# A change to a kernel

A Trainium2 kernel in raw Bass. Each change is traced through the code before it is run; then its result is given, and at the end why.

## The inputs

From the reference program:

~~~python
kernel_name = 'mk_flamingo_gated_d2_seqx_r4_fdd3f1'
~~~

The reference program's inputs, by name, type and shape:

~~~text
x: float32 [32, 128, 256]
ctx_1024: float32 [32, 128, 256]
mask_BxS2_ik0: int32 [32, 128]
g_xattn: float32 [2]
g_ffn: float32 [2]
L0_xattn_Wq: float32 [256, 256]
L0_xattn_bq: float32 [256]
L0_xattn_Wk: float32 [256, 256]
L0_xattn_bk: float32 [256]
L0_xattn_Wv: float32 [256, 256]
L0_xattn_bv: float32 [256]
L0_xattn_Wo: float32 [256, 256]
L0_xattn_bo: float32 [256]
L0_ffn_Wr: float32 [256, 8]
L0_ffn_br: float32 [8]
L0_ffn_W_up: float32 [4, 256, 682]
L0_ffn_b_up: float32 [4, 682]
L0_ffn_W_down: float32 [8, 682, 256]
L0_ffn_b_down: float32 [8, 256]
L1_xattn_w_sim: float32 [768]
L1_xattn_b_sim: float32 [1]
L1_xattn_W_qv: float32 [1024, 256]
L1_xattn_b_qv: float32 [256]
L1_ffn_wg: float32 [256, 8]
L1_ffn_W: float32 [8, 256, 256]
L1_ffn_b: float32 [8, 256]
~~~

## The kernel

This version passes the check below. Parts that the changes do not touch are left out, as marked.

~~~python
import numpy as np
import concourse.bass as bass
from concourse import mybir
from contextlib import ExitStack
F32 = mybir.dt.float32
BF16 = mybir.dt.bfloat16
I32 = mybir.dt.int32
ALU = mybir.AluOpType
ACT = mybir.ActivationFunctionType
AX = mybir.AxisListType
REDUCE_MAX = bass.bass_isa.ReduceOp.max
P = 128
BATCHES, SEQ, D = 32, 128, 256
TOKENS = BATCHES * SEQ
QUAD = 4
QT = QUAD * P
QUADS = TOKENS // QT
HALVES = D // P
HEADS, HD = 16, 16
EXPERTS = 8
CAP = TOKENS // EXPERTS
FFN = 682
# ... lines 23 to 39 left out
def setup(nc, S, T):
    with ExitStack() as ctx:
# ... lines 42 to 50 left out
        def _(sp):
# ... lines 52 to 60 left out
        def _(pool):
# ... lines 62 to 72 left out
        def _(dve):
# ... lines 74 to 76 left out
        def _(act):
            act.wait_ge(loaded, 48)
            nc.scalar.activation(S["tanh_g"][:], gates[:], ACT.Tanh).then_inc(tanhed, 1)
def project_qkv(nc, S, T):
    with ExitStack() as ctx:
        sb = lambda n, s, d=F32: ctx.enter_context(nc.sbuf_tensor(n, s, d))
# ... lines 83 to 115 left out
        def _(sp):
# ... lines 117 to 122 left out
            def store(q, par):
                sp.wait_ge(lo_s, 4 * q + 4)
                for j, name in enumerate(("qparts", "kparts")):
# ... lines 126 to 131 left out
            for i, w in enumerate(("Wq", "Wk", "Wv")):
                sp.dma_start((wq, wk, wv)[i][:], T[w].rearrange("(h p) n -> p h n", p=P)).then_inc(weights, 16)
            for j in range(2):
                sp.dma_start(bias_v[:, j, :], T["bv"].partition_broadcast(P)).then_inc(weights, 16)
                sp.dma_start(bias_qk[:, j, :], T[("bq", "bk")[j]].rearrange("(h p) -> p h", p=P), allow_slow_non_contiguous=True).then_inc(weights, 16)
            load(1, 1, True)
            with sp.Fori(0, QUADS // 2 - 1) as pair:
                for par in range(2):
                    load(pair * 2 + (par + 2), par, False)
                    store(pair * 2 + par, par)
# ... lines 142 to 147 left out
        def _(pool):
# ... lines 149 to 154 left out
        def _(dve):
# ... lines 156 to 204 left out
            with dve.Fori(1, QUADS // 2 - 1) as pair:
                for par in range(2):
                    quad(pair * 2 + par, par, False, False)
                    statistics(pair * 2 + (par + 2), par, pair * 16 + 32)
# ... lines 209 to 211 left out
        def _(act):
            def quad(q, par, first):
# ... lines 214 to 218 left out
                for h in range(HALVES):
# ... lines 220 to 222 left out
                    nc.scalar.activation(parts[par][:, 0, h, 0, :], ps_q[h][:], ACT.Identity,
                                         bias=bias_qk[:, 0, h:h + 1]).then_inc(hi_s, 1)
                for h in range(HALVES):
                    act.wait_ge(k_ps, q + 1)
                    nc.scalar.activation(parts[par][:, 1, h, 0, :], ps_k[h][:], ACT.Identity,
                                         bias=bias_qk[:, 1, h:h + 1]).then_inc(hi_s, 1)
# ... lines 229 to 231 left out
            with act.Fori(1, QUADS // 2) as pair:
                for par in range(2):
                    quad(pair * 2 + par, par, False)
        @block.tensor
        def _(pe):
# ... lines 237 to 274 left out
            with pe.Fori(1, QUADS // 2) as pair:
                for par in range(2):
                    quad(pair * 2 + par, par, pair * 16 + 16, False)
# ... lines 278 to 304 left out
def attention(nc, S, T):
    ROWS, SHIFTED, HALF = 3 * HD + 1, 3 * HD + 3, 64
    PAIRS = HEADS // 2
    with ExitStack() as ctx:
        sb = lambda n, s, d=F32: ctx.enter_context(nc.sbuf_tensor(n, s, d))
        sem = ctx.enter_context(Semaphores(nc)).new
        ident, ident_b = S["ident"], S["ident_b"]
        wo, wr = sb("wo", [P, HALVES, D]), sb("wr", [P, HALVES, EXPERTS])
        bo, br = sb("bo", [P, D]), sb("br", [P, EXPERTS])
# ... lines 314 to 329 left out
        x1, xn = ([sb(f"b_{n}_{i}", [P, 2, D]) for i in range(2)] for n in ("x1", "xn"))
# ... lines 331 to 333 left out
        ps = [ctx.enter_context(nc.psum_tensor(f"pb{i}", [P, 512], F32)) for i in range(8)]
# ... lines 335 to 337 left out
        ps_lg, ps_key = ps_ctxT[:, 0:EXPERTS], ps_ctxT[:, 0:2 * BATCHES]
# ... lines 339 to 356 left out
        FIRST, END = -3, TILES + 3
        of_tile = lambda t: slice(t % QUAD * P, (t % QUAD + 1) * P)
        of_quad = lambda q: slice(q * QUAD, (q + 1) * QUAD)
# ... lines 360 to 363 left out
        def _(sp):
            def load_stacks(q, halves=(0, 1)):
                if q >= 3:
                    sp.wait_ge(st_ps, 2 * QUAD * (q - 2))
                toks = slice(q * QT, (q + 1) * QT)
                for half in halves:
                    at = half * HALF
                    heads = lambda name, part: T[name][part, half * P:(half + 1) * P, toks].rearrange("(h r) t -> r h t", r=HD)
                    for i in range(2):
                        sp.dma_start(qs[q % 3][at + i * HD:at + (i + 1) * HD, :, :], heads("qparts", 0)).then_inc(q_in[q % 3], 16)
                    sp.dma_start(qs[q % 3][at + 2 * HD:at + 3 * HD, :, :], heads("qparts", 1)).then_inc(q_in[q % 3], 16)
                    for i, part in enumerate((0, 1, 0)):
                        sp.dma_start(ks[q % 3][at + i * HD:at + (i + 1) * HD, :, :], heads("kparts", part)).then_inc(k_in[q % 3], 16)
                    sp.dma_start(ks[q % 3][at + 3 * HD:at + ROWS, :, :], T["mask_row"][toks].unsqueeze(0).unsqueeze(0).broadcast_to(
# ... lines 378 to 426 left out
        def _(pool):
# ... lines 428 to 472 left out
        def _(dve):
# ... lines 474 to 547 left out
        def _(act):
# ... lines 549 to 561 left out
            def exponentials(t, u):
# ... lines 563 to 565 left out
                for b in range(2):
                    A.activation(probs[2 * u + b][:], ps_st[b][:].rearrange("p (h q) -> p h q", h=4), ACT.Exp,
                                 bias=key_cols[:, 1, t:t + 1], scale=key_cols[:, 0, t:t + 1]).then_inc(exp_s, 1)
# ... lines 569 to 595 left out
        def _(pe):
# ... lines 597 to 701 left out
ROW0 = D + EXPERTS
# ... lines 703 to 705 left out
SEG = P // EXPERTS
TOK_T = TOKENS // P
def running_count(nc, mask, tri, ones, ps):
    nc.tensor.matmul(ps[:, 0:EXPERTS * TOK_T], tri[:], mask, start=True, stop=True)
    return nc.tensor.matmul(ps[:, EXPERTS * TOK_T:], ones[:], mask, start=True, stop=True)
def route_top_k(nc, S, T):
    E, TT, N = EXPERTS, TOK_T, EXPERTS * TOK_T
    with ExitStack() as ctx:
        sb = lambda n, s, d=F32: ctx.enter_context(nc.sbuf_tensor(n, s, d))
# ... lines 715 to 746 left out
        ps = [ctx.enter_context(nc.psum_tensor(f"pc{i}", [P, 512], F32)) for i in range(5)]
        ps_k, ps_n, ps_t, ps_c, ps_i = ps
# ... lines 749 to 759 left out
        def _(sp):
# ... lines 761 to 767 left out
        def _(pool):
# ... lines 769 to 792 left out
        def _(act):
# ... lines 794 to 804 left out
        def _(dve):
# ... lines 806 to 828 left out
            with dve.Fori(0, ROUNDS // UNROLL) as r:
                for u in range(UNROLL):
# ... lines 831 to 841 left out
                    V.tensor_scalar(reached[:], ps_n[:, 0:3], CAP - 0.5, None, ALU.is_ge, ALU.add,
# ... lines 843 to 850 left out
            V.tensor_copy(thr_b[:], ps_t[:, 0:E]).then_inc(thrb_s, 1)
# ... lines 852 to 866 left out
            V.tensor_reduce(n_above[:], ps_t[:, N:2 * N].rearrange("p (e t) -> p e t", e=E), AX.X, ALU.add).then_inc(red_s, 1)
            ranks(ps_c, 0)
            dve.wait_ge(red_s, 1)
            V.tensor_tensor(rank[:], rank[:], n_above[:].unsqueeze(2).broadcast_to([P, E, TT]), ALU.add).then_inc(early_s, 1)
            dve.wait_ge(early_s, 1)
            V.scalar_tensor_tensor(early[:].rearrange("p e t -> p (e t)"), rank[:].rearrange("p e t -> p (e t)"), CAP - 0.5,
                                   equal[:].rearrange("p e t -> p (e t)"), ALU.is_lt, ALU.mult).then_inc(mix_s, 1)
            dve.wait_ge(mix_s, 1)
            V.tensor_tensor(chosen[:], early[:], above[:], ALU.add).then_inc(ch_s, 1)
            dve.wait_ge(cnt2_s, 1)
            ranks(ps_i, 1)
            V.tensor_scalar(rank[:], rank[:], 2.0 * TOKENS, None, ALU.add).then_inc(pos_s, 1)
            dve.wait_ge(pos_s, 1)
            V.scalar_tensor_tensor(pos_i[:].rearrange("p e t -> p (e t)"), chosen[:].rearrange("p e t -> p (e t)"), -2.0 * TOKENS,
                                   rank[:].rearrange("p e t -> p (e t)"), ALU.mult, ALU.add).then_inc(posi_s, 1)
            dve.wait_ge(posi_s, 1)
            V.tensor_scalar(dig_i[:, 0], pos_i[:], 4, None, ALU.logical_shift_right).then_inc(dg_s, 1)
            V.tensor_scalar(dig_i[:, 1], pos_i[:], 15, None, ALU.bitwise_and).then_inc(dg_s, 1)
            dve.wait_ge(dg_s, 2)
            V.tensor_copy(dig[:], dig_i[:]).then_inc(dgb_s, 1)
            dve.wait_ge(dgb_s, 1)
            for e in range(E):
                par = e % 2
                if e >= 2:
                    dve.wait_ge(idx_ps, e - 1)
                    dve.wait_ge(hott_s, e - 1)
                    dve.wait_ge(hotv_s, e - 1)
                V.tensor_tensor(hot_b[par][:], ramp[:, 0:16].unsqueeze(1).broadcast_to([P, TT, 16]),
                                dig[:, 1, e, :].unsqueeze(2).broadcast_to([P, TT, 16]), ALU.is_equal).then_inc(hotb_s, 1)
                V.tensor_tensor(hot_a[par][:], ramp[:].unsqueeze(1).broadcast_to([P, TT, 32]),
                                dig[:, 0, e, :].unsqueeze(2).broadcast_to([P, TT, 32]), ALU.is_equal).then_inc(hot_s, 1)
            dve.wait_ge(idx_ps, E)
            V.tensor_copy(idx_b[:].rearrange("a g e v c -> a e v g c"),
                          ps_n[0:32, 0:E * 32].rearrange("a (e v g c) -> a e v g c", e=E, v=2, g=4)).then_inc(idxf_s, 1)
            dve.wait_ge(spr_ps, 1)
            V.tensor_copy(idx_f[:], ps_c[:, 0:E * 8].rearrange("p (e v c) -> p e v c", e=E, v=2)).then_inc(idxi_s, 1)
            dve.wait_ge(idxi_s, 1)
            V.scalar_tensor_tensor(S["idx"][:], idx_f[:, :, 1, :], float(P), idx_f[:, :, 0, :], ALU.mult, ALU.add)
        @block.tensor
        def _(pe):
            pe.wait_ge(sc_s, 1)
            for j in range(2):
                ins = nc.tensor.transpose(ps_k[:, j * P:(j + 1) * P], score[:, j * SEG:(j + 1) * SEG, :].rearrange("p t e -> p (t e)"),
                                          S["ident"][:])
            ins.then_inc(keyT_s, 1)
            pe.wait_ge(bit_s, 8)
            with pe.Fori(0, ROUNDS) as i:
                pe.wait_ge(cntb_s, i + 1)
                nc.tensor.matmul(ps_n[:, 0:3], same[:], count[:], start=True, stop=True).then_inc(tot_s, 1)
            pe.wait_ge(row_s, 1)
            nc.tensor.transpose(ps_t[:, 0:E], thr_row[:], S["ident"][0:E, 0:E]).then_inc(thrT_s, 1)
            pe.wait_ge(cmp_s, 2)
            pe.wait_ge(tab_s, 5)
            pe.wait_ge(thrb_s, 1)
            flat = lambda m: m[:].rearrange("p e t -> p (e t)")
            nc.tensor.matmul(ps_t[:, N:2 * N], S["ones_b"][:], flat(above), start=True, stop=True)
            running_count(nc, flat(equal), S["before"], S["ones_b"], ps_c).then_inc(cnt1_s, 1)
            pe.wait_ge(ch_s, 1)
            running_count(nc, flat(chosen), S["before"], S["ones_b"], ps_i).then_inc(cnt2_s, 1)
            for e in range(E):
                pe.wait_ge(hot_s, e + 1)
                pe.wait_ge(hotv_s, e + 1)
                pe.wait_ge(hott_s, e + 1)
                for t in range(TT):
                    ins = nc.tensor.matmul(ps_n[0:32, e * 32:(e + 1) * 32], hot_a[e % 2][:, t, :],
                                           hot_v[e % 2][:, t].rearrange("p v b -> p (v b)"), start=(t == 0), stop=(t == TT - 1))
                ins.then_inc(idx_ps, 1)
            pe.wait_ge(idxf_s, 1)
            pe.wait_ge(sel_s, 2)
            for g in range(4):
                ins = nc.tensor.matmul(ps_c[:, 0:E * 8], spread[:, g, :], idx_b[:, g].rearrange("a e v c -> a (e v c)"),
                                       start=(g == 0), stop=(g == 3))
            ins.then_inc(spr_ps, 1)
def expert_choice_ffn(nc, S, T):
    MT = -(-FFN // P)
    LAST = FFN - (MT - 1) * P
    ST = CAP // P
    with ExitStack() as ctx:
        sb = lambda n, s, d=F32: ctx.enter_context(nc.sbuf_tensor(n, s, d))
        two = lambda n, s, d=F32: [sb(f"{n}{i}", s, d) for i in range(2)]
        sem = ctx.enter_context(Semaphores(nc)).new
        ident = S["ident"]
# ... lines 949 to 955 stand in the diff
        rows_in = [[sem(f"pd_rows{i}_{c}") for c in range(ST)] for i in range(2)]
        up_in, b_in, dn_in = ([sem(f"pd_{n}{i}") for i in range(2)] for n in ("up", "b_in", "dn"))
# ... lines 958 to 965 stand in the diff
                i = g % 2
                if g >= 2:
# ... lines 968 to 985 stand in the diff
            for e in range(1, EXPERTS):
                expert(e)
                if e % 2 and e // 2 + 2 < EXPERTS // 2:
                    group(e // 2 + 2)
        @block.gpsimd
        def _(pool):
            def gather(e):
                if e >= 2:
                    pool.wait_ge(t_ps, e - 1)
                    pool.wait_ge(gate_s, e - 1)
                for c in range(ST):
                    pool.indirect_dma_start(
# ... lines 998 to 1006 stand in the diff
                        in_=y[e % 2][:, c, :], in_offset=None, compute_op=ALU.add).then_inc(added, 16)
            gather(0)
            gather(1)
            for e in range(EXPERTS):
                if e + 2 < EXPERTS:
                    gather(e + 2)
                add(e)
            pool.wait_ge(added, EXPERTS * 16 * ST)
        @block.vector
        def _(dve):
            for i in range(2):
                nc.vector.memset(mid[i][MT - 1][:], 1.0).then_inc(one_s, 1)
            def prepare(e):
                i = e % 2
                dve.wait_ge(t_ps, e + 1)
                if e >= 2:
                    dve.wait_ge(u_ps, (e - 1) * MT)
                nc.vector.tensor_copy(gT[i][:, 1, :], ps_t[1][:]).then_inc(gT_s, 1)
                for c in range(ST):
                    dve.wait_ge(rows_in[i][c], 16 * (e // 2 + 1))
                if e >= 2:
                    dve.wait_ge(y_s, (e - 1) * ST)
                nc.vector.tensor_scalar(gate[i][:], rows[i][:, :, D + e], S["tanh_g"][:, 2:3], None, ALU.mult).then_inc(gate_s, 1)
            prepare(0)
            for e in range(EXPERTS):
# ... lines 1032 to 1040 stand in the diff
        def _(act):
            act.wait_ge(one_s, 2)
            for e in range(EXPERTS):
                i = e % 2
                act.wait_ge(t_ps, e + 1)
# ... lines 1046 to 1063 stand in the diff
                        ins = nc.tensor.transpose(ps_t[h][:, c * P:(c + 1) * P], rows[e % 2][:, c, h * P:(h + 1) * P], ident[:])
                ins.then_inc(t_ps, 1)
            def up(e):
                pe.wait_ge(up_in[e // 2 % 2], 16 * (e // 4 + 1))
                pe.wait_ge(gT_s, (e + 1) * 2)
# ... lines 1069 to 1090 stand in the diff
                if e + 1 < EXPERTS:
                    turn(e + 1)
                down(e)
ROW1 = D + 4
DROPPED = 2 * TOKENS
def deep_steps(engine, emit, head, tail):
    for k in range(-head, 8):
        emit(Step(0, k))
    with engine.Fori(2, TILES // 4 - 1) as base:
        for k in range(4):
            emit(Step(base, k))
    for k in range(4 + tail):
        emit(Step(TILES // 4 - 1, k))
def bidirectional_attention(nc, S, T):
    E = EXPERTS
    with ExitStack() as ctx:
        sb = lambda n, s, d=F32: ctx.enter_context(nc.sbuf_tensor(n, s, d))
        two = lambda n, s, d=F32: [sb(f"{n}{i}", s, d) for i in range(2)]
        sem = ctx.enter_context(Semaphores(nc)).new
        ident = S["ident"]
        w_f = sb("w_f", [P, 4, HALVES, D])
        w_sim = sb("w_sim", [P, 3, HALVES])
        w1_row, b_sim = sb("w1_row", [P, D]), sb("b_sim", [P, 1])
        b_qv = sb("b_qv", [P, D])
        wg, wg_mid = sb("wg", [P, HALVES, E]), sb("wg_mid", [P, HALVES, E])
        ones = sb("d_ones", [P, P])
        x_in = [sb(f"dx_in{i}", [P, QUAD, D]) for i in range(3)]
        c_in = [sb(f"dc_in{i}", [P, QUAD, D]) for i in range(3)]
        stats, stats4 = sb("d_stats", [P, QUAD, 6]), sb("d_stats4", [P, QUAD, 6])
        moments, moments4 = two("d_moments", [P, QUAD, 2]), two("d_moments4", [P, QUAD, 2])
        vareps, vareps4 = sb("d_vareps", [P, QUAD]), sb("d_vareps4", [P, QUAD])
        rstd, shift = two("d_rstd", [P, QUAD]), two("d_shift", [P, QUAD])
        enc = two("enc", [P, QUAD, D])
        prod = sb("d_prod", [P, QUAD, D])
        s1 = two("d_s1", [P, QUAD])
        encT = two("encT", [P, HALVES, QT])
        encW, cT = sb("encW", [P, HALVES, QT]), sb("d_cT", [P, HALVES, QT])
        neg_max, row_sum, inv = two("d_neg_max", [P, QUAD]), two("d_row_sum", [P, QUAD]), sb("d_inv", [P, QUAD])
        a_w, a_n, aT = two("a_w", [P, QUAD, P]), sb("a_n", [P, QUAD, P]), sb("d_aT", [P, QUAD, P])
        v = sb("d_v", [P, QUAD])
        v_top, v_sum, v_inv = sb("d_v_top", [QUAD, 1]), sb("d_v_sum", [QUAD, 1]), sb("d_v_inv", [QUAD, 1])
        v_exp, v_row = sb("d_v_exp", [QUAD, P]), sb("d_v_row", [QUAD, P])
        batt, hc_col = sb("d_batt", [P, QUAD]), sb("d_hc_col", [P, QUAD, HALVES])
        hqT, ehqT = two("hqT", [P, HALVES, QT]), two("ehqT", [P, HALVES, QT])
        w_c = two("d_w_c", [P, QUAD, HALVES, D])
        xb = two("dxb", [P, QUAD, D])
        x3T = sb("d_x3T", [P, HALVES, QT])
        rows = sb("d_rows", [P, TILES, ROW1])
        lgs = sb("r_lgs", [P, QUAD, E])
        prob, first = sb("r_prob", [P, QUAD, E]), sb("r_first", [P, QUAD, E])
        rev_i, rev = sb("r_rev_i", [P, QUAD, E], I32), sb("r_rev", [P, QUAD, E])
        base_i, base = sb("r_base_i", [P, QUAD, E], I32), sb("r_base", [P, QUAD, E])
        tok_i = sb("r_tok_i", [P, TILES], I32)
        tmax, tsum, gate, best = (sb("r_" + n, [P, QUAD]) for n in ("tmax", "tsum", "gate", "best"))
        chosen = sb("r_chosen", [P, QUAD, E], BF16)
        seen = sb("r_seen", [P, E])
        rank, kept, place = sb("r_rank", [P, QUAD, E]), sb("r_kept", [P, QUAD, E]), sb("r_place", [P, QUAD, E])
        slot = sb("r_slot", [P, QUAD])
        dest = sb("r_dest", [P, TILES, 1], I32)
        ps = [ctx.enter_context(nc.psum_tensor(f"pe{i}", [P, 512], F32)) for i in range(8)]
        ps_e, ps_c, ps_s, ps_o, ps_m = ps[0:2], ps[2:4], ps[4], ps[5:7], ps[7]
        ps_x3, ps_hq, ps_cnt = ps_e, ps_c, ps_o[1]
        wf_s, w_s, thb_s, tab_s, mid_ps, mid_s = (sem("pe_" + n) for n in ("wf", "w", "thb", "tab", "mid_ps", "mid"))
        x_in_s, c_in_s = [sem(f"pe_xin{i}") for i in range(3)], [sem(f"pe_cin{i}") for i in range(3)]
        (st_s, mom_s, ve_s, rstd_s, shift_s, enc_s, prod_s, s1_s, te_ps, tc_ps, encT_s, cT_s, encW_s, sim_ps, max_s, exp_s, inv_s,
         an_s, at_ps, aT_s, v_s, vt_ps, vtop_s, vexp_s, vinv_s, vrow_s, batt_ps, batt_s, hc_ps, hcol_s, wc_s, hq_ps, hqT_s, ehqT_s,
         xb_s, out_ps, x3_s, st4_s, mom4_s, ve4_s, rstd4_s, x3_ps, x3T_s, lg_ps, lgs_s, stored_s) = (sem("pe_" + n) for n in (
            "st", "mom", "ve", "rstd", "shift", "enc", "prod", "s1", "te_ps", "tc_ps", "encT", "cT", "encW", "sim_ps", "max", "exp",
            "inv", "an", "at_ps", "aT", "v", "vt_ps", "vtop", "vexp", "vinv", "vrow", "batt_ps", "batt", "hc_ps", "hcol", "wc", "hq_ps",
            "hqT", "ehqT", "xb", "out_ps", "x3", "st4", "mom4", "ve4", "rstd4", "x3_ps", "x3T", "lg_ps", "lgs", "stored"))
        sub_s, pexp_s, chosen_s, cnt_ps, counted_s, slot_s, dest_s, sent_s, chain, put_chain = (sem("pr_" + n) for n in (
            "sub", "exp", "chosen", "cnt_ps", "counted", "slot", "dest", "sent", "chain", "put_chain"))
        block = ctx.enter_context(nc.Block())
        x_t = T["resid"].rearrange("(t p) d -> p t d", p=P)
        c_t = T["ctx"].rearrange("(t p) d -> p t d", p=P)
        out_t = T["out"].rearrange("(t p) d -> p t d", p=P)
        FIRST, LAST = -2, QUADS + 3
        is_quad = lambda q: 0 <= q < QUADS
        tiles_of = lambda q: slice(q * QUAD, (q + 1) * QUAD)
        over_d = lambda m: m.unsqueeze(1).broadcast_to([P, QUAD, D])
        dma16 = lambda q: 16 * (q // 3 + 1)
        @block.sync
        def _(sp):
# ... lines 1174 to 1185 left out
            sp.dma_start(w_sim[:], T["w_sim"].rearrange("(w h p) -> p w h", p=P, h=HALVES), allow_slow_non_contiguous=True).then_inc(w_s, 16)
# ... lines 1187 to 1205 left out
        def _(pool):
# ... lines 1207 to 1209 left out
            G.iota(base_i[:], [[0, QUAD], [CAP, E]], base=-DROPPED, channel_multiplier=0).then_inc(tab_s, 1)
# ... lines 1211 to 1223 left out
            def elementwise(q, j):
# ... lines 1225 to 1227 left out
                cols = slice(j * 2 * P, (j + 1) * 2 * P)
                G.tensor_tensor(ehqT[q % 2][:, :, cols], hqT[q % 2][:, :, cols], encT[q % 2][:, :, cols], ALU.mult).then_inc(ehqT_s, 1)
            for s in range(FIRST, LAST):
# ... lines 1231 to 1262 left out
        def _(dve):
# ... lines 1264 to 1301 left out
            def residual(q, j):
                dve.wait_ge(out_ps, 2 * q + j + 1)
                dve.wait_ge(xb_s, q + 1)
                pair = slice(q * QUAD + 2 * j, q * QUAD + 2 * j + 2)
                V.scalar_tensor_tensor(rows[:, pair, 0:D], ps_o[j][:].rearrange("p (t d) -> p t d", d=D), S["tanh_g"][:, 1:2],
# ... lines 1307 to 1354 left out
            def put(u):
# ... lines 1356 to 1361 left out
                V.scalar_tensor_tensor(flat(kept), flat(rank), CAP - 0.5, flat(chosen), ALU.is_lt, ALU.mult).then_inc(put_chain, 1)
# ... lines 1363 to 1373 left out
            for s in range(FIRST, LAST):
# ... lines 1375 to 1392 left out
                if s == -2:
                    dve.wait_ge(w_s, 80)
                    dve.wait_ge(mid_ps, 1)
                    for h in range(HALVES):
                        V.scalar_tensor_tensor(wg_mid[:, h, :], ps_m[:, 0:E], -1.0 / D, wg[:, h, :], ALU.mult, ALU.add).then_inc(mid_s, 1)
# ... lines 1398 to 1417 left out
        def _(act):
            A = nc.scalar
            def normalise(q):
# ... lines 1421 to 1425 left out
                for t in range(QUAD):
                    A.activation(enc[q % 2][:, t, :], x_in[q % 3][:, t, :], ACT.Identity, bias=shift[q % 2][:, t:t + 1],
                                 scale=rstd[q % 2][:, t:t + 1]).then_inc(enc_s, 1)
            for s in range(FIRST, LAST):
                if is_quad(s + 1):
                    normalise(s + 1)
                if is_quad(s):
# ... lines 1433 to 1435 left out
                    for t in range(QUAD):
                        A.activation(a_w[s % 2][:, t, :], ps_s[:, t * P:(t + 1) * P], ACT.Exp, bias=neg_max[s % 2][:, t:t + 1],
# ... lines 1438 to 1441 left out
                if is_quad(s):
                    act.wait_ge(vtop_s, s + 1)
                    A.activation(v_exp[:], ps_m[0:QUAD, 0:P], ACT.Exp, bias=v_top[:], accum_out=v_sum[:]).then_inc(vexp_s, 1)
# ... lines 1445 to 1471 left out
        def _(pe):
# ... lines 1473 to 1492 left out
            def out(q, t):
# ... lines 1494 to 1500 left out
                cols = slice(t * P, (t + 1) * P)
                here = ps_o[t // 2][:, t % 2 * D:(t % 2 + 1) * D]
                for h in range(HALVES):
                    M.matmul(here, hqT[q % 2][:, h, cols], w_f[:, 1, h, :], start=(h == 0), stop=False)
                for h in range(HALVES):
                    M.matmul(here, ehqT[q % 2][:, h, cols], w_f[:, 2, h, :], start=False, stop=False)
                pe.wait_ge(wc_s, 2 * QUAD * q + 2 * t + 2)
                for h in range(HALVES):
                    ins = M.matmul(here, encT[q % 2][:, h, cols], w_c[q % 2][:, t, h, :], start=False, stop=(h == HALVES - 1))
# ... lines 1510 to 1580 left out
            for s in range(FIRST, LAST):
                if is_quad(s):
                    similarity(s)
                if s == 0:
                    pe.wait_ge(wf_s, 16)
                    pe.wait_ge(mid_s, 2)
# ... lines 1587 to 1609 left out
def first_choice_ffn(nc, S, T):
    ST = CAP // P
    with ExitStack() as ctx:
        sb = lambda n, s, d=F32: ctx.enter_context(nc.sbuf_tensor(n, s, d))
        two = lambda n, s, d=F32: [sb(f"{n}{i}", s, d) for i in range(2)]
        sem = ctx.enter_context(Semaphores(nc)).new
        rows, xn = [sb(f"g_rows{i}", [P, ST, ROW1]) for i in range(4)], [sb(f"g_xn{i}", [P, ST, D]) for i in range(3)]
        rT = two("g_rT", [P, HALVES, CAP])
        w, bias = ([sb(f"g_{n}{i}", s) for i in range(4)] for n, s in (("w", [P, HALVES, D]), ("b", [P, D])))
        yb, y, idx = two("g_yb", [P, ST, D]), two("g_y", [P, ST, D]), two("g_idx", [P, ST], I32)
        ps = [ctx.enter_context(nc.psum_tensor(f"pg{i}", [P, 512], F32)) for i in range(8)]
        sent = [sem(f"pg_sent{i}") for i in range(2)]
        in_s, w_in = ([sem(f"pg_{n}{i}") for i in range(4)] for n in ("in", "w"))
        xn_s, t_ps, rT_s, y_ps, yb_s, y_s, idx_s = (sem("pg_" + n) for n in ("xn", "t_ps", "rT", "y_ps", "yb", "y", "idx"))
# ... lines 1624 to 1626 left out
        def _(sp):
            def emit(e, par, first, last):
                if e >= 4:
                    sp.wait_ge(y_s, (e - 3) * ST)
                sp.dma_start(rows[e % 4][:], slots_t[:, bass.ds(e * ST, ST), :]).then_inc(in_s[e % 4], 16)
                sp.dma_start(w[e % 4][:], T["W1"][bass.ds(e, 1)].rearrange("a (h p) n -> p (a h) n", p=P)).then_inc(w_in[e % 4], 16)
                sp.dma_start(bias[e % 4][:], T["b1"][bass.ds(e, 1), :].rearrange("a n -> (a n)").partition_broadcast(P)).then_inc(w_in[e % 4], 16)
            for e in range(EXPERTS):
                emit(e, e % 2, e < 2, e == EXPERTS - 1)
        @block.gpsimd
        def _(pool):
            for e in range(EXPERTS):
                pool.wait_ge(idx_s, e + 1)
                for c in range(ST):
                    pool.wait_ge(y_s, e * ST + c + 1)
# ... lines 1642 to 1644 left out
            for par in range(2):
                pool.wait_ge(sent[par], 16 * ST * EXPERTS // 2)
        @block.scalar
        def _(act):
            def emit(e, par, first, last):
                for h in range(HALVES):
                    act.wait_ge(t_ps, e + 1)
                    if not first:
                        act.wait_ge(y_ps, (e - 1) * 2)
                    nc.scalar.activation(rT[par][:, h, :], ps[par * 2 + h][:], ACT.Copy).then_inc(rT_s, 1)
            for e in range(EXPERTS):
                emit(e, e % 2, e < 2, e == EXPERTS - 1)
        @block.vector
        def _(dve):
            def norm(e):
# ... lines 1660 to 1662 left out
                for c in range(ST):
                    nc.vector.tensor_scalar(xn[e % 3][:, c, :], rows[e % 4][:, c, 0:D], rows[e % 4][:, c, D:D + 1], rows[e % 4][:, c, D + 1:D + 2],
                                            ALU.subtract, ALU.mult).then_inc(xn_s, 1)
            def emit(e, par, first, last):
                if e + 2 < EXPERTS:
                    norm(e + 2)
                if not first:
                    dve.wait_ge(sent[par], 16 * (e // 2) * ST)
                nc.vector.tensor_scalar(idx[par][:], rows[e % 4][:, :, D + 3], -1.0, float(TOKENS), ALU.mult, ALU.add).then_inc(idx_s, 1)
                dve.wait_ge(w_in[e % 4], 32 * (e // 4 + 1))
                for j in range(2):
                    dve.wait_ge(y_ps, e * 2 + (j + 1))
                    nc.vector.tensor_tensor(yb[par][:, 2 * j:2 * j + 2, :], ps[4 + par * 2 + j][:].rearrange("p (c d) -> p c d", c=2),
                                            bias[e % 4][:].unsqueeze(1).broadcast_to([P, 2, D]), ALU.add).then_inc(yb_s, 1)
                    dve.wait_ge(yb_s, e * 2 + (j + 1))
                    for c in (2 * j, 2 * j + 1):
                        nc.vector.scalar_tensor_tensor(y[par][:, c, :], yb[par][:, c, :], rows[e % 4][:, c, D + 2:D + 3],
                                                       rows[e % 4][:, c, 0:D], ALU.mult, ALU.add).then_inc(y_s, 1)
            norm(0)
            norm(1)
            for e in range(EXPERTS):
                emit(e, e % 2, e < 2, e == EXPERTS - 1)
        @block.tensor
        def _(pe):
            def turn(e, par, first):
                pe.wait_ge(xn_s, (e + 1) * ST)
                if not first:
                    pe.wait_ge(rT_s, (e - 1) * 2)
                for h in range(HALVES):
                    for c in range(ST):
                        ins = nc.tensor.transpose(ps[par * 2 + h][:, c * P:(c + 1) * P], xn[e % 3][:, c, h * P:(h + 1) * P], S["ident"][:])
                ins.then_inc(t_ps, 1)
            def emit(e, par, first, last):
# ... lines 1696 to 1701 left out
                for c in range(ST):
# ... lines 1703 to 1705 left out
                    if c % 2:
                        ins.then_inc(y_ps, 1)
            turn(0, 0, True)
            for e in range(EXPERTS):
                emit(e, e % 2, e < 2, e == EXPERTS - 1)
def program(nc, T):
    with ExitStack() as ctx:
        def keep(name, shape, dtype=F32):
            return ctx.enter_context(nc.sbuf_tensor("s_" + name, shape, dtype))
        S = {name: keep(name, shape, dtype) for name, shape, dtype in (
            ("ident", [P, P], F32), ("ident_b", [P, P], BF16), ("minus_half", [P, QUAD], F32), ("eps", [P, QUAD], F32), ("spare", [P, 1], F32), ("tanh_g", [P, 4], F32),
            ("zero", [P, ROW1], F32), ("logits", [P, TILES, EXPERTS], F32), ("ones_b", [P, P], BF16), ("before", [P, P], BF16),
            ("keep", [P, EXPERTS, TILES], F32))}
# ... lines 1719 to 1721 left out
        with ExitStack() as routed:
            S["score"] = routed.enter_context(nc.sbuf_tensor("s_score", [P, TILES, EXPERTS], F32))
            S["idx"] = routed.enter_context(nc.sbuf_tensor("s_idx", [P, EXPERTS, CAP // P], I32))
# ... lines 1725 to 1728 left out
def kernel(**inputs):
# ... lines 1730 to 1737 left out
    for name in ("Wr", "br", "W_up", "b_up", "W_down", "b_down"):
# ... lines 1739 to 1745 left out
    arrays, T = {}, {}
# ... lines 1747 to 1749 left out
        T[name] = nc.dram_tensor("in_" + name, a.shape, mybir.dt.from_np(a.dtype), kind="ExternalInput").ap()
# ... lines 1751 to 1754 left out
        T[name] = nc.dram_tensor("scratch_" + name, shape, dtype, kind="Internal").ap()
# ... lines 1756 to 1759 left out
~~~

## The check

Each version is built for the chip and then run in the instruction-level simulator with its race detector on. The run must end, and the outputs must be finite and agree with the reference within bounds. A version can fail by a data race, a semaphore race, a deadlock, NaN or inf, wrong values, a read of memory that it has not written, or a refusal by the build. The simulator fills memory that was never written with NaN and refuses most reads of bytes that still belong to an earlier tile.

## Change 1, to the kernel above

~~~diff
--- before.py
+++ after.py
@@ -949,7 +949,7 @@
         rows, gate = two("rows", [P, ST, ROW0]), two("gate", [P, ST])
         gT = two("gT", [P, HALVES, CAP])
         w_up, b_up, w_dn = two("w_up", [P, HALVES, FFN]), two("b_up", [P, MT]), two("w_dn", [P, MT, D])
-        mid = [[sb(f"mid{i}_{m}", [P if m < MT - 1 else 64, CAP]) for m in range(MT)] for i in range(2)]
+        mid = [[sb(f"mid{i}_{m}", [P, CAP if m < MT - 1 else CAP // 2]) for m in range(MT)] for i in range(2)]
         y = two("y", [P, ST, D])
         banks = [ctx.enter_context(nc.psum_tensor(f"pd{i}", [P, 512], F32)) for i in range(8)]
         ps_t, ps_y, ps_u = banks[0:2], banks[2:4], banks[4:8]
@@ -958,8 +958,11 @@
         added, one_s, t_ps, gT_s, gate_s, u_ps, mid_s, y_ps, y_s = (sem("pd_" + n) for n in (
             "added", "one", "t_ps", "gT", "gate", "u_ps", "mid", "y_ps", "y"))
         block = ctx.enter_context(nc.Block())
+        ORDER = (0, 2, 1, 3)
         width = lambda m: P if m < MT - 1 else LAST
-        here = lambda c: ps_y[c % 2][:, c // 2 * D:(c // 2 + 1) * D]
+        here = lambda c: (ps_y, ps_t)[c % 2][c // 2][:, 0:D]
+        half_of = lambda c, n: slice(c // 2 * (P // 2), c // 2 * (P // 2) + n)
+        mid_at = lambda k: k + 1 + k // MT + (k % MT == MT - 1)
         @block.sync
         def _(sp):
             def group(g):
@@ -968,18 +971,21 @@
                     sp.wait_ge(u_ps, (g - 1) * 2 * MT)
                 sp.dma_start(w_up[i][:], T["W_up"][g].rearrange("(h p) f -> p h f", p=P)).then_inc(up_in[i], 16)
                 if g >= 2:
-                    sp.wait_ge(mid_s, (g - 1) * 2 * MT)
+                    sp.wait_ge(mid_s, mid_at((g - 1) * 2 * MT - 1))
                 sp.dma_start(b_up[i][:, 0:MT - 1], T["b_up"][g, 0:(MT - 1) * P].rearrange("(m p) -> p m", p=P),
                              allow_slow_non_contiguous=True).then_inc(b_in[i], 16)
-                sp.dma_start(b_up[i][0:LAST, MT - 1:MT], T["b_up"][g:g + 1, (MT - 1) * P:].rearrange("a p -> p a"),
-                             allow_slow_non_contiguous=True).then_inc(b_in[i], 16)
+                for c in (0, 2):
+                    sp.dma_start(b_up[i][half_of(c, LAST), MT - 1:MT], T["b_up"][g:g + 1, (MT - 1) * P:].rearrange("a p -> p a"),
+                                 allow_slow_non_contiguous=True).then_inc(b_in[i], 16)
             def expert(e):
                 i = e % 2
                 if e >= 2:
                     sp.wait_ge(y_ps, (e - 1) * ST)
                 sp.dma_start(w_dn[i][:, 0:MT - 1, :], T["W_down"][e, 0:(MT - 1) * P].rearrange("(m p) d -> p m d", p=P)).then_inc(dn_in[i], 16)
-                sp.dma_start(w_dn[i][0:LAST, MT - 1, :], T["W_down"][e, (MT - 1) * P:]).then_inc(dn_in[i], 16)
-                sp.dma_start(w_dn[i][LAST:LAST + 1, MT - 1, :], T["b_down"][e:e + 1]).then_inc(dn_in[i], 16)
+                for c in (0, 2):
+                    at = half_of(c, 0).start
+                    sp.dma_start(w_dn[i][at:at + LAST, MT - 1, :], T["W_down"][e, (MT - 1) * P:]).then_inc(dn_in[i], 16)
+                    sp.dma_start(w_dn[i][at + LAST:at + LAST + 1, MT - 1, :], T["b_down"][e:e + 1]).then_inc(dn_in[i], 16)
             group(0)
             expert(0)
             group(1)
@@ -998,9 +1004,9 @@
                         out=rows[e % 2][:, c, :], out_offset=None, in_=T["rows0"],
                         in_offset=bass.IndirectOffsetOnAxis(ap=S["idx"][:, e, c:c + 1], axis=0)).then_inc(rows_in[e % 2][c], 16)
             def add(e):
-                for c in range(ST):
-                    pool.wait_ge(y_s, e * ST + c + 1)
-                    if e and c == 0:
+                for j, c in enumerate(ORDER):
+                    pool.wait_ge(y_s, e * ST + j + 1)
+                    if e and j == 0:
                         pool.wait_ge(added, e * 16 * ST)
                     pool.indirect_dma_start(
                         out=T["resid"], out_offset=bass.IndirectOffsetOnAxis(ap=S["idx"][:, e, c:c + 1], axis=0),
@@ -1032,9 +1038,9 @@
                 if e + 1 < EXPERTS:
                     prepare(e + 1)
                 dve.wait_ge(gate_s, e + 1)
-                for c in range(ST):
-                    dve.wait_ge(y_ps, e * ST + c + 1)
-                    if e >= 2 and c == 0:
+                for j, c in enumerate(ORDER):
+                    dve.wait_ge(y_ps, e * ST + j + 1)
+                    if e >= 2 and j == 0:
                         dve.wait_ge(added, (e - 1) * 16 * ST)
                     nc.vector.tensor_scalar(y[e % 2][:, c, :], here(c), gate[e % 2][:, c:c + 1], None, ALU.mult).then_inc(y_s, 1)
         @block.scalar
@@ -1046,18 +1052,26 @@
                 if e >= 2:
                     act.wait_ge(u_ps, (e - 1) * MT)
                 nc.scalar.activation(gT[i][:, 0, :], ps_t[0][:], ACT.Copy).then_inc(gT_s, 1)
-                act.wait_ge(b_in[e // 2 % 2], 32 * (e // 4 + 1))
+                act.wait_ge(b_in[e // 2 % 2], 48 * (e // 4 + 1))
                 for m in range(MT):
                     n, k = width(m), e * MT + m
                     act.wait_ge(u_ps, k + 1)
                     if e >= 2 and m == 0:
                         act.wait_ge(y_ps, (e - 1) * ST)
-                    nc.scalar.activation(mid[i][m][0:n, :], ps_u[k % 4][0:n, :], ACT.Silu, bias=b_up[e // 2 % 2][0:n, m:m + 1]).then_inc(mid_s, 1)
+                    if m < MT - 1:
+                        nc.scalar.activation(mid[i][m][:], ps_u[k % 4][:], ACT.Silu, bias=b_up[e // 2 % 2][:, m:m + 1]).then_inc(mid_s, 1)
+                    else:
+                        for c in (0, 2):
+                            at = half_of(c, n)
+                            nc.scalar.activation(mid[i][m][at, :], ps_u[k % 4][at, 0:CAP // 2], ACT.Silu,
+                                                 bias=b_up[e // 2 % 2][at, m:m + 1]).then_inc(mid_s, 1)
         @block.tensor
         def _(pe):
             def turn(e):
                 if e >= 1:
                     pe.wait_ge(gT_s, e * 2)
+                if e >= 2:
+                    pe.wait_ge(y_s, (e - 1) * ST)
                 for c in range(ST):
                     pe.wait_ge(rows_in[e % 2][c], 16 * (e // 2 + 1))
                     for h in range(HALVES):
@@ -1069,22 +1083,33 @@
                 for m in range(MT):
                     n, k = width(m), e * MT + m
                     if k >= 4:
-                        pe.wait_ge(mid_s, k - 3)
-                    for h in range(HALVES):
-                        ins = nc.tensor.matmul(ps_u[k % 4][0:n, :], w_up[e // 2 % 2][:, h, m * P:m * P + n], gT[e % 2][:, h, :],
-                                               start=(h == 0), stop=(h == HALVES - 1))
+                        pe.wait_ge(mid_s, mid_at(k - 4))
+                    for h in range(HALVES):
+                        w = w_up[e // 2 % 2][:, h, m * P:m * P + n]
+                        if m < MT - 1:
+                            ins = nc.tensor.matmul(ps_u[k % 4][:], w, gT[e % 2][:, h, :], start=(h == 0), stop=(h == HALVES - 1))
+                        else:
+                            for c in (0, 2):
+                                ins = nc.tensor.matmul(ps_u[k % 4][half_of(c, n), 0:CAP // 2], w, gT[e % 2][:, h, c * P:(c + 2) * P],
+                                                       start=(h == 0), stop=(h == HALVES - 1))
                     ins.then_inc(u_ps, 1)
             def down(e):
-                pe.wait_ge(dn_in[e % 2], 48 * (e // 2 + 1))
-                pe.wait_ge(mid_s, (e + 1) * MT)
-                for c in range(ST):
-                    if e or c >= 2:
-                        pe.wait_ge(y_s, e * ST + c - 1)
-                    for m in range(MT):
-                        n = P if m < MT - 1 else LAST + 1
-                        ins = nc.tensor.matmul(here(c), mid[e % 2][m][0:n, c * P:(c + 1) * P], w_dn[e % 2][0:n, m, :],
-                                               start=(m == 0), stop=(m == MT - 1))
-                    ins.then_inc(y_ps, 1)
+                pe.wait_ge(dn_in[e % 2], 80 * (e // 2 + 1))
+                pe.wait_ge(mid_s, mid_at((e + 1) * MT - 1))
+                for pair in (0, 1):
+                    if pair == 0 and e:
+                        pe.wait_ge(y_s, (e - 1) * ST + 2)
+                    if pair == 1 and e + 1 < EXPERTS:
+                        pe.wait_ge(gT_s, (e + 2) * 2)
+                    for c in (pair, pair + 2):
+                        at = half_of(c, LAST + 1)
+                        nc.tensor.matmul(here(c), mid[e % 2][MT - 1][at, c % 2 * P:(c % 2 + 1) * P], w_dn[e % 2][at, MT - 1, :],
+                                         start=True, stop=False)
+                    for c in (pair, pair + 2):
+                        for m in range(MT - 1):
+                            ins = nc.tensor.matmul(here(c), mid[e % 2][m][:, c * P:(c + 1) * P], w_dn[e % 2][:, m, :],
+                                                   start=False, stop=(m == MT - 2))
+                        ins.then_inc(y_ps, 1)
             turn(0)
             for e in range(EXPERTS):
                 up(e)
~~~

### Trace

1. The hunks, in order.
 - `mid[i][MT-1]` goes from [64, 512] to [128, 256].
 - `here(c)` now gives each chunk its own bank: c=0 `ps_y[0]`, c=1 `ps_t[0]`, c=2 `ps_y[1]`, c=3 `ps_t[1]`. New names are `ORDER`, `half_of` and `mid_at`.
 - `group`: the `mid_s` threshold is recomputed, and the last bias column is loaded to partitions 0:42 and 64:106 (three DMAs on `b_in`).
 - `expert`: the last `w_dn` slot is loaded twice (five DMAs on `dn_in`).
 - Pool `add` and the Vector result loop follow `ORDER`.
 - Scalar: `b_in` threshold 48; the last m becomes two activations, each incrementing `mid_s`.
 - PE `turn` gains a `y_s` wait; `up` splits its last m into two column halves; `down` is rewritten in pairs with new waits.

2. Constants: MT = 6, LAST = 682 - 640 = 42, ST = 4, CAP = 512. `half_of(0, 42)` is 0:42 and `half_of(2, 42)` is 64:106; with 43 they are 0:43 and 64:107.

3. Does `mid_at` match the increments? Each expert now increments `mid_s` 5 + 2 = 7 times. `mid_at(4)` = 5, `mid_at(5)` = 6+0+1 = 7, `mid_at(6)` = 7+1 = 8, `mid_at(11)` = 12+1+1 = 14. The `group` reload at g=2 waits for 14, the end of experts 0 and 1, which used that bias buffer. `up` at k=9 waits `mid_at(5)` = 7, so both halves have been read from bank 1 before it is rewritten. The counts agree.

4. DMA counts: `b_in` takes 3 × 16 = 48 per group and `dn_in` takes 5 × 16 = 80 per expert. The waits `48 * (e // 4 + 1)` and `80 * (e // 2 + 1)` demand the whole of each load. Reload of `w_dn` at e=2 waits `y_ps` ≥ 4, which is all of down(0).

5. Is every row of the last chunk written before it is read? `memset(mid[i][MT - 1][:], 1.0)` covers all 128 partitions, so rows 42 and 106 hold ones, and Scalar waits `one_s` ≥ 2 before its first write. Activations fill 0:42 and 64:106. `w_dn` has 0:43 and 64:107 loaded. Row 106 times the `b_down` row supplies the bias for c = 2, 3. Columns: `mid[5][64:106, 0:256]` holds tokens 256:512, and `c % 2 * P` selects the right 128 of them. Values look right.

6. Operand legality. `up` writes 42 output partitions starting at 64, a permitted column tile, and `down` reads both operands from partition 64. The Trainium skill's page on TensorE allows tile starts at 0/32/64/96. In `up`, the two start=True matmuls share a bank but touch quadrants 0-1 and 2-3; the PSUM page limits a first-matmul clear to the quadrants written, so neither destroys the other's sum.

7. In `down`, the two row tiles of a pair go to different banks (`ps_y[0]` and `ps_y[1]`, or `ps_t[0]` and `ps_t[1]`), so different row tiles do not meet in one bank. The full-K matmuls that follow use every row group. Accumulation opens with the partial-K matmul, start=True, and ends at m = 4; no other group is open in that bank.

8. `ORDER` against the PE: pair 0 finishes c = 0, 2, pair 1 finishes c = 1, 3. `y_ps` rises in the order 0, 2, 1, 3, and Vector waits `e * ST + j + 1` along the same order. Pool's `y_s` waits match as well.

9. Does anything wait in a cycle? PE runs up(e), turn(e+1), down(e). Vector runs prepare(e+1), then the results of e. down(1) pair 1 waits `gT_s` ≥ 6: Scalar's share comes after expert 1's activations, fed by up(1), and Vector's share needs turn(2), already issued, and `u_ps` ≥ 6. turn(2) waits `y_s` ≥ 4, produced by down(0), earlier. No cycle shows.

10. Bank ownership of `ps_y`: down(e) pair 0 waits `(e - 1) * ST + 2`, so chunks 0 and 2 of e-1 have been read. That is exactly the two readers of `ps_y[0]` and `ps_y[1]`.

11. Bank ownership of `ps_t`, middle trip e=3. Earlier readers: Vector's results c = 1, 3 of expert 2, and the copies to `gT` for expert 4. turn(4) waits `y_s` ≥ 12, so all of expert 2's results are read; down(3) pair 1 waits `gT_s` ≥ 10, so both copies of expert 4 are done. First trip e=0: there is no earlier result, and `gT_s` ≥ 4 covers turn(1). Both are ordered.

12. Last trip, e=7. The guard `if pair == 1 and e + 1 < EXPERTS` skips the `gT_s` wait. The `gT` copies themselves are covered, since up(7) waited `gT_s` ≥ 16. But no turn(8) exists, so the wait in `turn` that would require `y_s` ≥ 28 never runs. The last `y_s` waits on PE are turn(7)'s 24 and down(7) pair 0's 6 × 4 + 2 = 26.

13. What does 26 prove? `y_s` after expert 5 is 24; 25 and 26 are expert 6's c = 0 and c = 2. The reads of `ps_t[0]` (c = 1, reaching 27) and `ps_t[1]` (c = 3, reaching 28) are not included. down(7) pair 1 then writes `here(1)` = `ps_t[0]` and `here(3)` = `ps_t[1]`.

14. Could another chain order them? `gT_s` 16 comes from prepare(7), which Vector issues before expert 6's results. `mid_s` up to 56 comes from Scalar, whose waits are `one_s`, `t_ps`, `u_ps`, `b_in` and `y_ps` ≥ 24, none of them from those reads. `dn_in` 320 follows Sync's wait `y_ps` ≥ 24. The `rows_in` waits were met by turn(7), earlier, and gather(7) depends on `gate_s` ≥ 6. None passes through `y_s` ≥ 27. The write and the reads are unordered, Vector against PE on one bank.

15. Would timing hide it? Pair 0's matmuls probably outlast the two Vector reads, so values may come out right, but a detector that asks for ordering still sees the gap. The PSUM page requires semaphore guards per bank and quadrant.

16. Weighing: counts, layouts and operands hold, and no deadlock is found. The one fault is the missing order at e=7 between Vector's reads of expert 6's chunks 1 and 3 and PE's writes to `ps_t`. It exists whatever the schedule; wrong values would need unlucky timing. The forecast is a data race on `ps_t`.

Verdict before the run: it fails with a data race (chance of passing: 6 in 100).

### Result

The version failed with a data race.

~~~text
PsumBankConflict: PSUM bank conflict (core 0): PE WRITE(pd0) and the earlier DVE READ(pd0) both use PSUM bank 0, partitions 0-31, and nothing orders them: the earlier instruction is DVE instruction #775 and engine PE is only synchronized with DVE instructions through #774.
Prior Instruction I-7082 : DVE TensorScalarPtr wait:S[pd_y_ps]>=27 out=[dt.float32@y0_set+256:[[1024, 128], [1, 256]]] in=[dt.float32@pd0_set:[[512, 128], [1, 256]], dt.float32@gate0_set+1:[[4, 128], [1, 1]]] op0=AluOpType.mult reverse0=False op1=AluOpType.bypass reverse1=False apply_transpose=False is_tensor_scalar_addr=False is_scalar_tensor_tensor=False is_tensor_tensor_scan=False negate_second_output=False  update:S[pd_y]++1
Current Instruction I-7731 :  PE Matmult out=[dt.float32@pd0_set:[[512, 128], [1, 256]]] in=[dt.float32@w_dn1_set+1280:[[1536, 43], [1, 256]], dt.float32@mid1_5_set+128:[[256, 43], [1, 128]]] start_tensor_calc=True stop_tensor_calc=False tile_size=(64, 128) tile_position=(0, 0) 
~~~

## Trying a fix

Steps 12 and 13 found it: the read waiting `pd_y_ps` ≥ 27 is expert 6's chunk 1, DVE #775; the matmul with `w_dn1`, `mid1_5+128` is down(7)'s chunk 1 on `pd0`, synchronized through #774. Pair 1's last trip must wait `y_s` ≥ 28, covering `ps_t[1]` too.

~~~diff
--- before.py
+++ after.py
@@ -1102,4 +1102,6 @@
                     if pair == 1 and e + 1 < EXPERTS:
                         pe.wait_ge(gT_s, (e + 2) * 2)
+                    elif pair == 1:
+                        pe.wait_ge(y_s, e * ST)
                     for c in (pair, pair + 2):
                         at = half_of(c, LAST + 1)
~~~

At e=7 the new wait asks for 28, the count after Vector's last result of expert 6, so both `ps_t` banks have been read before pair 1 writes them. Those results need down(6) and earlier scatters, not down(7), so no cycle arises. Earlier trips keep the `gT_s` wait together with the `y_s` wait in `turn`. A second fault after the first conflict remains possible, in numerics or the partial-row matmuls, but none is visible. Chance of passing: 90 in 100.

The patched version passed the check.

The run confirms that the patch cures the fault for the check; the patched version was not run on a chip. At e = 7 pair 1 waits for `y_s` ≥ 28, so both `ps_t` reads are ordered, while pair 0 keeps its wait for 26. No other printed place shows the same gap.

## Why change 1 failed

The rule, from the Trainium skill's page on PSUM, is that two engines on one bank and quadrant need ordering. Before the change `here` used only `ps_y`, and `down` waited `y_s` ≥ e * ST + c - 1. Overlap on a chip would raise a collision error, and the reads could return wrong data. `up(7)` and pair 0 run before the write, but only the count of 26 is guaranteed there, and whether the accesses would overlap on a chip was not run.

The trace in hindsight. The forecast was right, by the real cause; steps 12 and 13 decided it. Recounting `mid_at` (5, 7, 8, 14), the 56 of `mid_s`, 48, 80, 320, the `gT_s` thresholds 6, 10 and 16, and the `y_ps` threshold 24 gives the same values. Step 15's "probably outlast" is a timing guess, not run. The patched version settles, for the check only, the doubts over counts, layouts, operands and deadlock in steps 3 to 10. The trace named no second fault, and the run showed none.

To carry over. When a PSUM bank is given a second use and its ordering comes through a wait in another stage of the loop, check the trips on which that stage does not run, here the last one, and count what the remaining waits prove.
